# A change to a kernel

A Trainium2 kernel in raw Bass. Each change is traced through the code before it is run; then its result is given, and at the end why.

## The inputs

From the reference program:

~~~python
kernel_name = 'mk_decoder_postln_d1_seqx_r4_37e981'
~~~

The reference program's inputs, by name, type and shape:

~~~text
x: float32 [16, 128, 256]
ctx_512: float32 [16, 128, 128]
itok_BxS2xS_0_7: int32 [16, 128, 128]
L0_attn_W_q: float32 [512, 256]
L0_attn_W_k: float32 [512, 256]
L0_attn_W_v: float32 [256, 256]
L0_attn_W_alpha_w: float32 [512, 256]
L0_attn_W_alpha_b: float32 [512]
L0_attn_W_o: float32 [256, 256]
L0_xattn_proj_in: float32 [8, 512, 256]
L0_xattn_proj_out: float32 [8, 256, 512]
L0_ffn_w1_w: float32 [1024, 256]
L0_ffn_w1_s: float32 [1024]
L0_ffn_w2_w: float32 [1024, 256]
L0_ffn_w2_s: float32 [1024]
L0_ffn_h1_w: float32 [1024, 1024]
L0_ffn_h1_s: float32 [1024]
L0_ffn_h2_w: float32 [1024, 1024]
L0_ffn_h2_s: float32 [1024]
L0_ffn_w3_w: float32 [256, 1024]
L0_ffn_w3_s: float32 [256]
~~~

## The kernel

This version passes the check below. Parts that the changes do not touch are left out, as marked.

~~~python
import math
from contextlib import ExitStack
import numpy as np
import concourse.bass as bass
from concourse import mybir
F32 = mybir.dt.float32
F32R = mybir.dt.float32r
I32 = mybir.dt.int32
ALU = mybir.AluOpType
ACT = mybir.ActivationFunctionType
AX_X = mybir.AxisListType.X
RMAX = bass.bass_isa.ReduceOp.max
P = 128
B, S, D = 16, 128, 256
H, DH = 8, 64
HD = H * DH
E, DX = 8, 512
F = 1024
DC, XC, FC = D // P, DX // P, F // P
J = 4
G = B // J
N = J * S
WP = 3 * HD + D
WX = DC * DX + XC * D
WF = 2 * DC * F + 2 * FC * F + FC * D
# ... lines 26 to 33 left out
PIECES = WF // PIECE
assert S == P and B * H == P and WF % PIECE == 0 and PIECES == 2 * (2 * 8 + 6)
def decoder_kernel(nc, x, xT, wproj, wo, wv_rows, wo_rows, alpha_b, ctx, itok, wx, wffn, ffn_s, w3_s, out):
    with ExitStack() as stack:
        base = [16512]
        def region(nbytes):
            at = base[0]
            base[0] += nbytes
            return at
        def at(name, offset, shape, dt=F32):
            return nc.alloc_sbuf_tensor_at(name, [P, *shape], dt, offset=offset)
        def at_r(name, offset, shape):
            return at(name, offset, shape, F32R)
        def both(name, offset, shape):
            return at(name + "_r", offset, shape, F32R), at(name + "_f", offset, shape)
        def sem(name):
            return stack.enter_context(nc.semaphore(name))
        o_x, o_xh, o_xl = region(B * D * 4), region(B * D * 4), region(B * D * 4)
        o_w, o_ha, o_hb = region(WF * 4), region(2 * FC * N * 4), region(2 * FC * N * 4)
        x_tok = at("x_tok", o_x, [B, D])
        xT_hi = at_r("xT_hi", o_xh, [DC, B * S])
        xT_lo = at_r("xT_lo", o_xl, [DC, B * S])
        def small(name, shape, dt=F32):
            return at(name, region(-(-4 * math.prod(shape) // 32) * 32), shape, dt)
        gates, ident, scales, neq = small("gates", [B, E]), small("ident", [P]), small("scales", [4, FC]), small("neq", [PIECES])
# ... lines 59 to 69 stand in the diff
        wp_hi = at_r("wp_hi", o_w, [DC, WP])
        wp_lo, wp_raw = both("wp_lo", o_w + 14336, [DC, WP])
        wo_hi = at_r("wo_hi", o_w + 28672, [DC, D])
        wo_lo, wo_raw = both("wo_lo", o_w + 30720, [DC, D])
        u_sb = at("u_sb", o_w, [B, D])
        vT_hi = at_r("vT_hi", o_w + 32768, [DC, B * S])
        vT_lo = at_r("vT_lo", o_w + 49152, [DC, B * S])
        ctx_sb = at("ctx_sb", o_w + 65536, [B, S])
# ... lines 78 to 83 left out
        bT, aT, mT, decT, betT, eT, rT, BT, AT = (
            at(n, o_ha + 20480 + 512 * i, [S]) for i, n in enumerate(
                ["bT", "aT", "mT", "decT", "betT", "eT", "rT", "BT", "AT"]))
        b_tok, a_tok = at("b_tok", o_ha + 26112, [B, H]), at("a_tok", o_ha + 26624, [B, H])
        masked = at("masked", o_ha + 27136, [4, S])
        v_size, v_sizes = at("v_size", o_ha + 29184, [N]), at("v_sizes", o_ha + 31232, [G * DC])
        v_rows = at("v_rows", o_w + 32768, [B, D])
        r_now, v_now, n_now, raw_now, mx_now, sg_now, w_row = (
            at(n, o_w + 49152 + 1024 * i, [D]) for i, n in enumerate(
# ... lines 93 to 100 stand in the diff
        xf_hi, xf_wide = both("xf_hi", o_xh, [DC, N])
        xf_lo = at_r("xf_lo", o_xh + 4096, [DC, N])
        s3_b = at("s3_b", o_xh + 8192, [D])
        y_s = at("y_s", o_xh + 9216, [2, D])
        silu = at("silu", o_xl, [2, N])
        hf = at("hf", o_xl + 4096, [3, N])
        xn2 = at("xn2", o_xl + 10240, [J, D])
        ha_hi, ha_wide = both("ha_hi", o_ha, [FC, N])
# ... lines 109 to 111 left out
        bank = [stack.enter_context(nc.psum_tensor(f"bank{i}", [P, 512], F32)) for i in range(8)]
# ... lines 113 to 185 left out
        s_xn_ok = sem("xn_ok")
        s_xT_mm = sem("xT_mm")
        s_xThi_ok = sem("xThi_ok")
        s_xTlo_ok = sem("xTlo_ok")
        s_up_mm = sem("up_mm")
        s_relu_ok = sem("relu_ok")
# ... lines 192 to 203 stand in the diff
        s_f_mv = sem("f_mv")
        s_f_ve = sem("f_ve")
        s_f_rstd = sem("f_rstd")
        s_f_xn = sem("f_xn")
        s_f_keep = sem("f_keep")
        s_f_T = sem("f_T")
# ... lines 210 to 240 left out
        def steps(eng, step):
            with eng.Fori(0, G - 1) as g:
                step(g, True)
            step(G - 1, False)
        def pairs_of_experts(eng, body):
            with eng.Fori(1, E // 2 - 1) as p:
                body(p, False)
            body(E // 2 - 1, True)
# ... lines 249 to 254 stand in the diff
                sp_.dma_start(w_row[:, :], rows[bass.ds(i, 1), :].rearrange("o d -> (o d)").partition_broadcast(P)
                              ).then_inc(s_fall_rowin, 16)
        def step_path_dma(sp_):
            sp_.wait_ge(s_fall_x, 1)
            sp_.dma_start(x_tok[:, :, :], x.rearrange("b t d -> t b d")).then_inc(s_fall_x, 16)
            row_products_dma(sp_, wv_rows, 0)
# ... lines 261 to 263 left out
            with sp_.Fori(0, S) as t:
# ... lines 265 to 268 left out
                sp_.dma_start(r_dram[:, bass.ds(t, 1), :].rearrange("p o d -> p (o d)"), r_now[:, :]).then_inc(s_fall_rin, 16)
            sp_.wait_ge(s_fall_rin, 16 * S + 16)
            with sp_.Fori(0, B) as b:
                sp_.wait_ge(s_fall_sum, b + 1)
                sp_.dma_start(r_heads[:, :, :], r_dram[bass.ds(b * H, H)].rearrange("h t d -> t h d")).then_inc(s_fall_rin, 16)
            sp_.wait_ge(s_fall_sum, B + 1)
            row_products_dma(sp_, wo_rows, D + 1)
        def row_products(dve, dst, src, done):
            dve.sem_inc(s_fall_row, 1)
            with dve.Fori(0, D) as i:
                dve.wait_ge(s_fall_rowin, (done + i) * 16 + 16)
                for b in range(B):
                    last = dve.scalar_tensor_tensor(out=w_scratch[:, b], in0=src[:, b], scalar=1.0, in1=w_row[:, :], op0=ALU.mult, op1=ALU.mult,
                                                    accum_out=dst[:, b, bass.ds(i, 1)])
                last.then_inc(s_fall_row, 1)
            dve.wait_ge(s_fall_row, done // D * (D + 1) + D + 1)
        def step_path(dve):
            dve.wait_ge(s_u_out, B + 4)
            dve.sem_inc(s_fall_x, 1)
            dve.wait_ge(s_fall_x, 17)
            row_products(dve, v_rows, x_tok, 0)
            for b in range(B):
                dve.tensor_scalar(sgn[:, 0:D], v_rows[:, b], 0.0, 2 * EPS, ALU.is_ge, ALU.mult).then_inc(s_fall_sgn, 1)
                dve.wait_ge(s_fall_sgn, 2 * b + 1)
                dve.scalar_tensor_tensor(out=v_rows[:, b], in0=sgn[:, 0:D], scalar=EPS, in1=v_rows[:, b],
                                         op0=ALU.subtract, op1=ALU.add).then_inc(s_fall_sgn, 1)
                dve.wait_ge(s_fall_sgn, 2 * b + 2)
            dve.sem_inc(s_fall_step, 1)
            dve.sem_inc(s_fall_rin, 16)
            dve.sem_inc(s_fall_sum, 1)
            dve.memset(r_now[:, :], 0.0)
            with dve.Fori(0, S) as t:
# ... lines 301 to 320 left out
                dve.scalar_tensor_tensor(out=r_now[:, :], in0=sg_now[:, :], scalar=EPS, in1=raw_now[:, :],
                                         op0=ALU.mult, op1=ALU.add).then_inc(s_fall_r, 1)
                dve.wait_ge(s_fall_r, t + 1)
            with dve.Fori(0, B) as b:
                dve.wait_ge(s_fall_rin, 16 * S + 16 + 16 + b * 16)
                dve.tensor_reduce(v_rows[:, bass.ds(b, 1)].rearrange("p o d -> p (o d)"), r_heads[:, :, :].rearrange("p h d -> p d h"),
                                  AX_X, ALU.add).then_inc(s_fall_sum, 1)
# ... lines 328 to 332 left out
        def _(sp_):
# ... lines 334 to 362 left out
            def load_expert(e, expert, units):
                sp_.wait_ge(s_up_mm, units * XC)
                sp_.dma_start(wx_raw[:, e, IN], wx[bass.ds(expert, 1), :, IN].rearrange("e p w -> p (e w)")).then_inc(wx_in[e][0], 16)
                sp_.wait_ge(s_down_mm, (units + 2) * J)
                sp_.dma_start(wx_raw[:, e, OUT], wx[bass.ds(expert, 1), :, OUT].rearrange("e p w -> p (e w)")).then_inc(wx_in[e][1], 16)
            load_expert(0, 2, 7)
            def pair(p, last):
                for u in range(8):
                    if not last or u < 6:
                        for i in range(2):
                            n = ((p - 1) * 8 + u) * 2 + i
                            sp_.wait_ge(s_stage_used, n + 1)
                            sp_.dma_start(stage[:, i], wffn[:, bass.ds(n * PIECE, PIECE)]).then_inc(stage_in[i], 16)
                    if u == 0:
                        load_expert(1, p * 2 + 1, p * 8)
                    if u == 4 and not last:
                        load_expert(0, p * 2 + 2, p * 8 + 4)
            pairs_of_experts(sp_, pair)
            sp_.wait_ge(s_up_mm, E * G * XC)
            sp_.dma_start(s3_b[:, :], w3_s.partition_broadcast(P)).then_inc(s_s3_in, 16)
            sp_.wait_ge(s_wide_f, 1)
# ... lines 384 to 392 left out
            for t in range(B - J, B):
                sp_.wait_ge(s_e_xo, t + 1)
                sp_.dma_start(out[t], x_tok[:, t]).then_inc(s_out_done, 16)
            sp_.wait_ge(s_out_done, 16 * B)
        @block.gpsimd
        def _(pool):
            pool.memset(ident[:, :], 0.0).then_inc(s_const_ok, 1)
# ... lines 400 to 403 left out
            pool.affine_select(out=ident[:, :], in_=ident[:, :], compare_op=ALU.not_equal, fill=1.0, base=0,
                               pattern=[[-1, P]], channel_multiplier=1).then_inc(s_const_ok, 1)
# ... lines 406 to 410 left out
            def low_v(n, g, c):
                pool.wait_ge(s_vhi_ok, n + 1)
                cols = bass.ds(g * N, N)
                pool.tensor_tensor(vT_lo[:, c, cols], vp[:, c], vT_hi[:, c, cols].bitcast(F32), ALU.subtract).then_inc(s_vlo_ok, 1)
            for j in range(J):
                low_half(j)
            def project(g, first, last):
                for j in range(J):
# ... lines 419 to 427 left out
                    at = j - (2 if first else 1)
                    if last:
                        for c in range(DC if j == 1 else 0):
                            low_v(g * DC + c, g, c)
                    elif 0 <= at < DC:
                        low_v(g * DC + at, g, at)
                    elif not first and not last:
                        quarter = (g - 1) * 2 + j // 3
                        pool.wait_ge(s_wxhi_ok, quarter + 1)
# ... lines 437 to 444 stand in the diff
            def root(g):
                pool.wait_ge(s_ve_ok, g)
                pool.tensor_tensor(rstd[:, :], var_eps[:, :], neghalf[:, :], ALU.pow).then_inc(s_rstd_ok, 1)
            pool.wait_ge(s_ve_first, 1)
            pool.tensor_tensor(rstd[:, :], var_eps[:, :], neghalf[:, :], ALU.pow).then_inc(s_rstd_ok, 1)
            pool.wait_ge(s_again, 1)
# ... lines 451 to 472 stand in the diff
                if not last:
                    ln_rstd(s_f_ve, s_f_rstd, g + 2)
                for part in range(3 if last else 1):
                    ln_rstd(s_e_ve, s_e_rstd, g + 1 + part, (slice(0, 2), slice(2, 3), slice(3, 4))[part] if last else slice(0, J))
            with pool.If(wide < 1):
                groups(pool, ffn, True)
# ... lines 479 to 483 left out
        def _(act):
            act.dma_start(x0T[:, 0:1], xT[:, 0:1]).then_inc(s_x00_in, 16)
            act.dma_start(x0T[:, 1:J], xT[:, 1:J]).then_inc(s_x0T_in, 16)
            act.dma_start(bias_b[:, :], alpha_b.partition_broadcast(P)).then_inc(s_bias_in, 16)
            act.preload_act_table_set("natural_log_exp_and_others")
            act.sem_inc(s_q_out, 2)
            act.sem_inc(s_k_out, 2)
            act.sem_inc(s_vsize_ok, 2)
            act.sem_inc(s_u_out, 4)
            def high_half(t):
                tile = lambda x_: x_[:, bass.ds(t, 1)].rearrange("p o c s -> p (o c) s")
                act.activation(tile(xs_hi), tile(x0T), ACT.Copy).then_inc(s_xs_hi_ok, 1)
            def high_v(n, g, c):
                act.wait_ge(s_v_out, n + 3)
                act.activation(vT_hi[:, c, bass.ds(g * N, N)], vp[:, c], ACT.Copy).then_inc(s_vhi_ok, 1)
                act.wait_ge(s_vsize_ok, n + 2)
                act.activation(v_size[:, :], vp[:, c], ACT.Abs, accum_out=v_sizes[:, bass.ds(n, 1)]).then_inc(s_vsize_ok, 1)
            act.wait_ge(s_x00_in, 16)
            high_half(0)
            for n, name in enumerate("aqkv"):
                c0, cn = COLS[name]
                for c in range(DC):
                    act.wait_ge(s_wa_in if name == "a" and c == 0 else wp_in[n], 16)
                    act.activation(wp_hi[:, c, c0:c0 + cn], wp_raw[:, c, c0:c0 + cn], ACT.Copy).then_inc(s_wp_hi_ok, 1)
# ... lines 508 to 517 left out
            def exponential(t, r):
                act.wait_ge(s_abs_ok, t + 1)
                act.activation(sp[:, r], sp[:, r], ACT.Exp, scale=-1.0).then_inc(s_exp_ok, 1)
# ... lines 521 to 523 left out
            def project(g, first, last):
                for j in range(J):
# ... lines 526 to 536 left out
                    act.activation(q_sb[:, r], bank[r * 3 + 1][:, :], ACT.Copy).then_inc(s_q_out, 1)
# ... lines 538 to 542 left out
                    if j < J - 1 or not last:
                        act.wait_ge(s_k_mm, t + 1)
                        act.activation(k_sb[:, r], bank[r * 3 + 2][:, :], ACT.Copy).then_inc(s_k_out, 1)
# ... lines 546 to 548 left out
                    at = j - (2 if first else 1)
# ... lines 550 to 554 left out
                    elif not first and not last:
# ... lines 556 to 558 left out
                        act.activation(wx_hi[:, 0, a], wx_raw[:, 0, a], ACT.Copy).then_inc(s_wxhi_ok, 1)
                    if j == 0 and last:
                        act.wait_ge(s_wo_in, 16)
                        act.activation(wo_hi[:, :, :], wo_raw[:, :, :], ACT.Copy).then_inc(s_wo_hi_ok, 1)
            groups_behind(act, project)
            def expert_high(e, n, parts=range(4)):
                for c in parts:
# ... lines 566 to 568 left out
                    act.activation(wx_hi[:, e, a], wx_raw[:, e, a], ACT.Copy).then_inc(s_wxhi_ok, 1)
            for t in range(J):
                act.wait_ge(s_u_mm, t + 1)
                act.activation(u_sb[:, t], UBANK[t % 4][:, 0:D], ACT.Copy).then_inc(s_u_out, 1)
            act.wait_ge(s_tab_d, 2)
            act.activation(decT[:, :], decT[:, :], ACT.Exp).then_inc(s_tab_exp, 1)
            act.activation(betT[:, :], betT[:, :], ACT.Exp).then_inc(s_tab_exp, 1)
            for t in range(J, B):
                act.wait_ge(s_u_mm, t + 1)
                act.activation(u_sb[:, t], UBANK[t % 4][:, 0:D], ACT.Copy).then_inc(s_u_out, 1)
# ... lines 579 to 594 stand in the diff
                        else:
# ... lines 596 to 607 stand in the diff
                    act.activation(x_tok[:, bass.ds(n0 + j, 1)].rearrange("p o d -> p (o d)"), xn2[:, j], ACT.Copy).then_inc(s_f_keep, 1)
# ... lines 609 to 630 stand in the diff
                act.wait_ge(s_f_hf, count + 1 + 4)
                act.activation(ha_hi[:, m], hf[:, m % 3], ACT.Copy).then_inc(s_f_hi, 1)
            def ffn(g, last, exact):
                for n in range(3 * FC):
                    layer, m = divmod(n, FC)
                    if exact and n == FC:
                        high(g * FC + FC - 1, FC - 1)
                    act.wait_ge(s_f_mm, (g * 3 * FC + n) + 1)
                    if layer == 0:
                        act.wait_ge(s_f_hf, g * FC + m + 3)
                        act.activation(silu[:, m % 2], bank[2 * (m % 4)][:, :], ACT.Silu, scale=scales[:, 0, m:m + 1]).then_inc(s_f_silu, 1)
                        if exact and m > 0:
                            high(g * FC + m - 1, m - 1)
                    else:
                        b = bank[m % 4]
                        if exact:
                            scale = scales[:, 1 + layer, m:m + 1]
                            act.activation([hb_hi, ha_hi][layer - 1][:, m], b[:, :], ACT.Gelu, scale=scale).then_inc(s_f_hi, 1)
                            act.wait_ge(s_f_lo, g * 3 * FC + n + 1)
                            act.activation(hf[:, n % 3], b[:, :], ACT.Gelu, scale=scale).then_inc(s_l_out, 1)
                        else:
                            dst = [hb_wide, ha_wide][layer - 1]
                            act.activation(dst[:, m], b[:, :], ACT.Gelu, scale=scales[:, 1 + layer, m:m + 1]).then_inc(s_l_out, 1)
# ... lines 654 to 665 left out
        def _(pe):
            def product(dst, pairs, inc=None):
                for n, (a, b) in enumerate(pairs):
                    mm = pe.matmul(dst, a, b, start=(n == 0), stop=(n == len(pairs) - 1))
                if inc is not None:
                    mm.then_inc(inc, 1)
                return mm
            def three(a_hi, a_lo, b_hi, b_lo):
                return [(a_hi, b_hi), (a_hi, b_lo), (a_lo, b_hi)]
# ... lines 675 to 683 left out
            def project(t, n):
# ... lines 685 to 688 left out
                for c in range(DC):
                    for i, (x_, w_) in enumerate(((xs_hi, wp_hi), (xs_lo, wp_hi), (xs_hi, wp_lo))):
                        if t == 0:
                            pe.wait_ge(s_wp_lo_ok if i == 2 else s_wp_hi_ok, n * DC + c + 1)
                        mm = pe.matmul(bank[r * 3 + n][:, :], x_[:, t, c], w_[:, c, c0:c0 + cn],
                                       start=(c == 0 and i == 0), stop=(c == DC - 1 and i == 2))
                mm.then_inc((s_a_mm, s_q_mm, s_k_mm)[n], 1)
# ... lines 696 to 716 left out
            pe.wait_ge(s_v_out, G * DC + 2)
# ... lines 718 to 721 left out
            pe.transpose(bank[0][:, 0:P], a_tok[:, :, :].rearrange("p b h -> p (b h)"), ident[:, :]).then_inc(s_ba_T, 1)
            pe.wait_ge(s_b_red, B + 2)
            pe.transpose(bank[3][:, 0:P], b_tok[:, :, :].rearrange("p b h -> p (b h)"), ident[:, :]).then_inc(s_ba_T, 1)
# ... lines 725 to 727 left out
            pe.transpose(bank[0][:, P:2 * P], BT[:, :], ident[:, :]).then_inc(s_B_T, 1)
# ... lines 729 to 731 left out
            for i in range(3):
                mm = pe.transpose(bank[3][0:1, (i + 1) * P:(i + 1) * P + P], extremes[:, i:i + 1], ident[:, :])
            mm.then_inc(s_extremes_T, 1)
            for t in range(2 * J + 2, 4 * J):
                output(t)
            pe.wait_ge(s_c_ok, 1)
            for _ in range(IDLE):
                pe.matmul(bank[0][:, 0:P], ident[:, :], ident[:, :], start=True, stop=True)
            pe.wait_ge(s_u_out, B + 4)
# ... lines 741 to 748 stand in the diff
                    pe.wait_ge(s_wxlo_ok, expert * 4 + 2)
                wi_hi = wx_hi[:, e, IN].rearrange("p (c d) -> p c d", c=DC)
                wi_lo = wx_lo[:, e, IN].rearrange("p (c d) -> p c d", c=DC)
                if b < 2:
                    pe.wait_ge(s_hlo_ok, unit * XC + c + 1)
                a, cols = slice(c * P, c * P + P), (slice(g * N, g * N + N) if isinstance(g, int) else bass.ds(g * N, N))
                product(bank[b][:, :], [pair for i in range(DC) for pair in three(
# ... lines 756 to 771 stand in the diff
            for c in range(XC):
                up(0, 0, 0, c, 0, 4 + c)
            for n in range(2 * G):
                for c in range(XC):
                    if n % 2 == 0 and n < 2 * G - 2 and c == 2:
                        turned(n // 2 + 1)
                    e, g = ((n + 1) % 2, (n + 1) // 2) if n < 2 * G - 1 else (0, 0)
                    up(n + 1, e, g, c, e if n < 2 * G - 1 else 2, c % 2)
                    down(n, n % 2, n % 2, c, n % 2)
# ... lines 781 to 792 stand in the diff
                        elif not last:
                            up(p * 8 + 8, 0, 0, c, p * 2 + 2, c % 2)
                        down(p * 8 + u, u % 2, u // G, c, p * 2 + u // G)
            pairs_of_experts(pe, pair)
            pe.wait_ge(s_wide_f, 1)
            wide = pe.value_load(wide_flag[0:1, 0:1], min_val=0, max_val=1)
            W1, W2, H1, H2, W3 = 0, DC * F, 2 * DC * F, 2 * DC * F + FC * F, 2 * DC * F + 2 * FC * F
            def ffn(g, last, exact):
                wf = wf_hi if exact else wf_raw
                x_parts = [xf_hi, xf_lo] if exact else [xf_wide]
                a_parts = [ha_hi, ha_lo] if exact else [ha_wide]
                b_parts = [hb_hi, hb_lo] if exact else [hb_wide]
                pe.wait_ge(s_f_xlo if exact else s_f_xhi, g * J + J)
# ... lines 806 to 812 stand in the diff
                        pe.wait_ge(s_f_hf, g * FC + m + 1)
                        mm = product(bank[b][:, :], [(wf[:, o + c * F + m * P:o + c * F + m * P + P], part[:, c])
                                                     for c in range(DC) for part in x_parts])
                    mm.then_inc(s_f_mm, 1)
                for layer, (o, parts) in enumerate(((H1, a_parts), (H2, b_parts))):
                    for m in range(FC):
# ... lines 819 to 823 left out
                        for k in range(FC):
# ... lines 825 to 831 left out
                            for i, part in enumerate(parts):
                                mm = pe.matmul(bank[m % 4][:, :], wf[:, o + k * F + m * P:o + k * F + m * P + P], part[:, k],
                                               start=(k == 0 and i == 0), stop=(k == FC - 1 and i == len(parts) - 1))
                        mm.then_inc(s_f_mm, 1)
# ... lines 836 to 839 left out
                for pair in ((0, 1), (2,), (3,)) if last else ((0, 1), (2, 3)):
                    for k in range(FC):
                        if pair[0] == 0:
                            pe.wait_ge(s_f_lo, g * 3 * FC + 2 * FC + k + 4) if exact else pe.wait_ge(s_l_out, g * 2 * FC + FC + k + 1)
                        for j in pair:
                            a = slice(j * S, j * S + S)
                            for i, part in enumerate(a_parts):
                                mm = pe.matmul(bank[4 + j][:, 0:D], part[:, k, a], wf[:, W3 + k * D:W3 + k * D + D],
                                               start=(k == 0 and i == 0), stop=(k == FC - 1 and i == len(a_parts) - 1))
                            if k == FC - 1:
                                mm.then_inc(s_e_y, 1)
# ... lines 851 to 859 left out
        def _(dve):
            dve.sem_inc(s_al_out, 2)
            dve.sem_inc(s_v_out, 2)
            dve.sem_inc(s_b_red, 2)
            dve.sem_inc(s_qk_ok, 2)
            dve.sem_inc(s_sp_ok, 2)
# ... lines 866 to 875 left out
            def gate(b, e, scratch):
# ... lines 877 to 880 left out
            def a_sum(t, r):
                dve.wait_ge(s_ln_ok, t + 1)
                dve.scalar_tensor_tensor(out=sp[:, r], in0=al[:, r], scalar=0.0, in1=sp[:, r], op0=ALU.max,
                                         op1=ALU.add).then_inc(s_sp_sum, 1)
                dve.wait_ge(s_sp_sum, t + 1)
                dve.tensor_reduce(a_tok[:, bass.ds(t, 1)].rearrange("p o h -> p (o h)"), sp[:, r].rearrange("p (h d) -> p h d", h=H),
                                  AX_X, ALU.add).then_inc(s_sp_ok, 1)
# ... lines 888 to 900 left out
            def project(g, first, last):
                for j in range(J):
# ... lines 903 to 922 left out
                    at = j - (2 if first else 1)
# ... lines 924 to 935 left out
            def group_row(g, j):
                return x_tok[:, bass.ds(g * J + j, 1)].rearrange("p o d -> p (o d)")
            def norm_means(n0, stats, means, var):
                for j in range(J):
                    dve.wait_ge(stats, n0 + j + 1)
                    dve.sem_inc(s_bn_tick, 1)
                    dve.bn_aggr(mv[:, j], bn[:, j]).then_inc(means, 1)
                dve.wait_ge(means, n0 + J)
                dve.tensor_scalar(var_eps[:, :], mv[:, :, 1], LN_EPS, None, ALU.add).then_inc(var, 1)
# ... lines 945 to 947 left out
            def row_sum(g, j, added):
                t = g * J + j
                dve.wait_ge(s_u_out, t + 1 + 4)
                dve.scalar_tensor_tensor(out=group_row(g, j), in0=u_sb[:, bass.ds(t, 1)].rearrange("p o d -> p (o d)"),
                                         scalar=c_tok[:, bass.ds(t, 1)], in1=group_row(g, j), op0=ALU.mult, op1=ALU.add).then_inc(added, 1)
            def row_stats(g, j, added, stats):
                t = g * J + j
                dve.wait_ge(added, t + 1)
                dve.sem_inc(s_bn_tick, 1)
                dve.bn_stats(bn[:, j], group_row(g, j)).then_inc(stats, 1)
# ... lines 958 to 971 left out
            dve.tensor_tensor(decT[:, 1:S], decT[:, 1:S], mT[:, 1:S], ALU.subtract).then_inc(s_tab_d, 1)
# ... lines 973 to 983 left out
            dve.wait_ge(s_vsize_ok, G * DC + 2)
            dve.tensor_reduce(extremes[:, 1:2], v_sizes[:, :], AX_X, ALU.max).then_inc(s_extremes_ok, 1)
            dve.wait_ge(s_B_T, 1)
            dve.tensor_reduce(c_tok[:, :], bank[0][:, P:2 * P].rearrange("p (b h) -> p b h", h=H), AX_X, ALU.add).then_inc(s_c_ok, 1)
# ... lines 988 to 996 left out
            rows = bank[3][0:1, P:4 * P].rearrange("o (i n) -> o i n", i=3)
            dve.tensor_reduce(extreme[0:1, 0:2], rows[:, 0:2], AX_X, ALU.max)
            link(dve.tensor_reduce(extreme[0:1, 2:3], rows[:, 2], AX_X, ALU.min))
            dve.tensor_scalar(products[0:1, 0:1], extreme[0:1, 0:1], extreme[0:1, 1:2], None, ALU.mult)
            link(dve.tensor_scalar(products[0:1, 1:2], extreme[0:1, 2:3], VANISH, None, ALU.mult))
            dve.tensor_tensor(flag[0:1, :], products[0:1, 0:1], products[0:1, 1:2], ALU.is_gt).then_inc(s_flag_ok, 1)
            dve.wait_ge(s_flag_ok, 1)
# ... lines 1004 to 1010 stand in the diff
                dve.sem_inc(s_e_mul, 1)
                def norm_apply(row, dst, g, root, normed):
                    dve.wait_ge(root, g + 1)
                    for j in range(J):
# ... lines 1015 to 1033 stand in the diff
                    if c == XC - 1:
# ... lines 1035 to 1045 stand in the diff
                    for c in range(XC):
                        low(g * 2 + 2, 0, c, c % 2)
                        if further:
                            rows_added(g + 2, c)
                        gated(g * 2 + 1, g, c, 1)
                        if front:
                            for e in range(2):
                                gate((g + 1) * J + c, e, masked_late[:, c * 2 + e])
                norm_apply(lambda j: group_row(0, j), lambda j: group_row(0, j), 0, s_rstd_ok, s_xn_ok)
                dve.sem_inc(s_again, 1)
# ... lines 1056 to 1064 left out
                def take_piece(p, u, i):
                    n = ((p - 1) * 8 + u) * 2 + i
                    dve.wait_ge(stage_in[i], (n - i) * 8 + 16)
                    dve.tensor_copy(wf_hi[:, bass.ds(n * PIECE, PIECE)], stage[:, i]).then_inc(s_st_cmp, 1)
                    dve.wait_ge(s_st_cmp, n + 1)
                    dve.scalar_tensor_tensor(out=stage[:, i], in0=stage[:, i], scalar=1.0, in1=wf_hi[:, bass.ds(n * PIECE, PIECE)].bitcast(F32),
                                             op0=ALU.mult, op1=ALU.not_equal, accum_out=neq[:, bass.ds(n, 1)]).then_inc(s_stage_used, 1)
                def norm2_stats(n0):
                    for j in range(J):
                        dve.bn_stats(bn[:, j], x_tok[:, bass.ds(n0 + j, 1)].rearrange("p o d -> p (o d)")).then_inc(s_f_bn, 1)
                    norm_means(n0, s_f_bn, s_f_mv, s_f_ve)
                def norm2_apply(n0, g):
                    norm_apply(lambda j: x_tok[:, bass.ds(n0 + j, 1)].rearrange("p o d -> p (o d)"), lambda j: xn2[:, j], g, s_f_rstd, s_f_xn)
# ... lines 1078 to 1084 stand in the diff
                    for u in range(8):
                        for c in range(XC):
                            if u < 7 or not last:
# ... lines 1088 to 1094 stand in the diff
                                gate(u * 2 + c // 2, p * 2 + 2 + c % 2, masked_late[:, c])
# ... lines 1096 to 1108 stand in the diff
                dve.wait_ge(s_small_in, 16)
                def low_part(g, n):
                    layer, m = divmod(n, FC)
                    dve.wait_ge(s_f_hi, g * 3 * FC + n + 1)
                    dst, hi = [(ha_lo, ha_hi), (hb_lo, hb_hi), (ha_lo, ha_hi)][layer]
                    dve.tensor_tensor(dst[:, m], hf[:, n % 3], hi[:, m].bitcast(F32), ALU.subtract).then_inc(s_f_lo, 1)
                def ffn(g, last, exact):
# ... lines 1116 to 1138 left out
                    def summed(j):
                        t = g * J + j
                        dve.wait_ge(s_e_y, t + 1)
                        dve.tensor_tensor(y_s[:, j % 2], bank[4 + j][:, 0:D], s3_b[:, :], ALU.mult).then_inc(s_e_mul, 1)
                        dve.wait_ge(s_e_mul, t + 2)
                        row = x_tok[:, bass.ds(t, 1)].rearrange("p o d -> p (o d)")
                        dve.tensor_tensor(row, y_s[:, j % 2], row, ALU.add).then_inc(s_e_add, 1)
                        dve.wait_ge(s_e_add, t + 1)
                        dve.sem_inc(s_bn_tick, 1)
                        dve.bn_stats(bn[:, j], row).then_inc(s_e_bn, 1)
                    def means(part):
                        for j in part:
                            dve.wait_ge(s_e_bn, g * J + j + 1)
                            dve.sem_inc(s_bn_tick, 1)
# ... lines 1153 to 1155 left out
                        dve.tensor_scalar(var_eps[:, a], mv[:, a, 1], LN_EPS, None, ALU.add).then_inc(s_e_ve, 1)
                    def scaled(part, n):
                        dve.wait_ge(s_e_rstd, n)
                        for j in part:
                            dve.tensor_scalar(group_row(g, j), group_row(g, j), mv[:, j, 0:1], rstd[:, j:j + 1], ALU.subtract, ALU.mult).then_inc(s_e_xo, 1)
# ... lines 1161 to 1228 left out
~~~

## The check

Each version is built for the chip and then run in the instruction-level simulator with its race detector on. The run must end, and the outputs must be finite and agree with the reference within bounds. A version can fail by a data race, a semaphore race, a deadlock, NaN or inf, wrong values, a read of memory that it has not written, or a refusal by the build. The simulator fills memory that was never written with NaN and refuses most reads of bytes that still belong to an earlier tile.

## Change 1, to the kernel above

~~~diff
--- before.py
+++ after.py
@@ -59,11 +59,13 @@
         expert_no = small("expert_no", [E])
         bn, mv, var_eps = small("bn", [J, 6]), small("mv", [J, 2]), small("var_eps", [J])
         rstd, neghalf, rstd_again = small("rstd", [J]), small("neghalf", [J]), small("rstd_again", [J])
-        extremes, extreme, products = small("extremes", [3]), small("extreme", [3]), small("products", [2])
-        wide_col, wide_all = small("wide_col", [1]), small("wide_all", [1])
+        extreme_all = small("extremes", [8])
+        extremes, extreme, products = extreme_all[:, 0:3], extreme_all[:, 3:6], extreme_all[:, 6:8]
+        wide_col = small("wide_col", [1])
         c_tok = small("c_tok", [B])
         flag, wide_flag = small("flag", [1], I32), small("wide_flag", [1], I32)
         stage = small("stage", [2, PIECE])
+        right = small("right", [2, D])
         assert base[0] <= 229344
         xs_hi = at_r("xs_hi", o_xh, [B, DC, S])
         xs_lo, x0T = both("xs_lo", o_xl, [B, DC, S])
@@ -93,8 +95,9 @@
                 ["r_now", "v_now", "n_now", "raw_now", "mx_now", "sg_now", "w_row"]))
         r_heads = at("r_heads", o_w + 57344, [H, D])
         w_scratch = at("w_scratch", o_ha, [B, D])
-        wx_hi = at_r("wx_hi", o_hb, [2, WX])
-        wx_lo, wx_raw = both("wx_lo", o_hb + 2 * WX * 4, [2, WX])
+        wx_both = at_r("wx_both", o_hb, [2, 2, WX])
+        wx_hi, wx_lo = wx_both[:, 0], wx_both[:, 1]
+        wx_raw = at("wx_raw", o_hb + 2 * WX * 4, [2, WX])
         hx_hi = at_r("hx_hi", o_ha, [2, XC, N])
         hx_lo = at_r("hx_lo", o_ha + 2 * XC * N * 4, [2, XC, N])
         wf_hi, wf_raw = both("wf_hi", o_w, [WF])
@@ -192,12 +195,14 @@
         s_hlo_ok = sem("hlo_ok")
         s_down_mm = sem("down_mm")
         s_gated_ok = sem("gated_ok")
+        s_right_ok = sem("right_ok")
+        s_row_ok = sem("row_ok")
         s_wxhi_ok = sem("wxhi_ok")
         s_wxlo_ok = sem("wxlo_ok")
         s_stage_used = sem("stage_used")
         s_st_cmp = sem("st_cmp")
         s_wide_c = sem("wide_c")
-        s_wide_a = sem("wide_a")
+        s_wide_mm = sem("wide_mm")
         s_wide_f = sem("wide_f")
         s_raw_in = sem("raw_in")
         s_f_bn = sem("f_bn")
@@ -249,6 +254,13 @@
         IN, OUT = slice(0, DC * DX), slice(DC * DX, WX)
         COLS = {"q": (0, HD), "k": (HD, HD), "a": (2 * HD, HD), "v": (3 * HD, D)}
         UBANK = [bank[i] for i in (1, 2, 6, 7)]
+        DBANK = [bank[i] for i in (2, 3, 6, 7)]
+        def x_bank(g, j):
+            if isinstance(g, int) and g == 0:
+                return bank[4 + j][:, 0:D]
+            return bank[4 + j // 2][:, j % 2 * D:j % 2 * D + D]
+        def norm_bank(n0, j):
+            return bank[(0, 1, 4, 5)[j] if isinstance(n0, int) and n0 == 0 else 4 + j][:, 0:D]
         def row_products_dma(sp_, rows, done):
             with sp_.Fori(0, D) as i:
                 sp_.wait_ge(s_fall_row, done + i + 1)
@@ -437,8 +449,15 @@
                         a = bass.ds(quarter * (WX // 4), WX // 4)
                         pool.tensor_tensor(wx_lo[:, 0, a], wx_raw[:, 0, a], wx_hi[:, 0, a].bitcast(F32), ALU.subtract).then_inc(s_wxlo_ok, 1)
             groups_behind(pool, project)
-            def expert_low(e, n):
-                for c in range(4):
+            def ln_rstd(sem_in, sem_out, n, a=slice(0, J)):
+                pool.wait_ge(sem_in, n)
+                pool.tensor_tensor(rstd[:, a], var_eps[:, a], neghalf[:, a], ALU.pow).then_inc(sem_out, 1)
+            def right_added(unit, g, j):
+                pool.wait_ge(s_right_ok, unit * J + j + 5)
+                row = x_tok[:, g * J + j]
+                pool.tensor_tensor(row, right[:, j % 2], row, ALU.add).then_inc(s_row_ok, 1)
+            def expert_low(e, n, parts=range(4)):
+                for c in parts:
                     pool.wait_ge(s_wxhi_ok, n * 4 + c + 1)
                     a = slice(c * WX // 4, (c + 1) * WX // 4)
                     pool.tensor_tensor(wx_lo[:, e, a], wx_raw[:, e, a], wx_hi[:, e, a].bitcast(F32), ALU.subtract).then_inc(s_wxlo_ok, 1)
@@ -451,22 +470,32 @@
             pool.tensor_tensor(rstd_again[:, :], var_eps[:, :], neghalf[:, :], ALU.pow).then_inc(s_again_ok, 1)
             pool.wait_ge(s_xn_ok, J)
             expert_low(1, 1)
-            def step(g, front):
-                if front:
-                    root(g + 1)
-            steps(pool, step)
-            expert_low(0, 2)
+            def step(g, further, last):
+                for j in range(J):
+                    right_added(g * 2, g, j)
+                    if last and j == 0:
+                        expert_low(0, 2, (0, 1))
+                for j in range(J):
+                    if further and j == 2:
+                        root(g + 2)
+                    right_added(g * 2 + 1, g, j)
+                    if last and j == 0:
+                        expert_low(0, 2, (2, 3))
+            root(1)
+            for g in range(G):
+                step(g, g < G - 2, g == G - 1)
             def pair(p, last):
-                expert_low(1, p * 2 + 1)
-                if not last:
-                    expert_low(0, p * 2 + 2)
-            pairs_of_experts(pool, pair)
-            def ln_rstd(sem_in, sem_out, n, a=slice(0, J)):
-                pool.wait_ge(sem_in, n)
-                pool.tensor_tensor(rstd[:, a], var_eps[:, a], neghalf[:, a], ALU.pow).then_inc(sem_out, 1)
-            ln_rstd(s_f_ve, s_f_rstd, 1)
-            pool.wait_ge(s_wide_c, 1)
-            pool.partition_all_reduce(wide_all[:, :], wide_col[:, :], P, RMAX).then_inc(s_wide_a, 1)
+                for u in range(8):
+                    for j in range(J):
+                        right_added(p * 8 + u, u % G, j)
+                        if u in (2, 3) and j % 2 == 0:
+                            expert_low(1, p * 2 + 1, ((u - 2) * 2 + j // 2,))
+                        if u in (6, 7) and j % 2 == 0 and not last:
+                            expert_low(0, p * 2 + 2, ((u - 6) * 2 + j // 2,))
+                    if u == 5 and last:
+                        ln_rstd(s_f_ve, s_f_rstd, 1)
+            for p in range(1, E // 2):
+                pair(p, p == E // 2 - 1)
             pool.wait_ge(s_wide_f, 1)
             wide = pool.value_load(wide_flag[0:1, 0:1], min_val=0, max_val=1)
             def ffn(g, last, exact):
@@ -579,16 +608,25 @@
             expert_high(1, 1)
             def halves_x(g):
                 for j in range(J):
-                    act.wait_ge(s_xT_mm, g * J + j + 1)
-                    act.activation(xT_hi[:, :, bass.ds((g * J + j) * S, S)], bank[4 + j][:, 0:D].rearrange("p (c s) -> p c s", c=DC),
+                    act.wait_ge(s_xT_mm, g * J + (j if g == 0 else j // 2 * 2 + 1) + 1)
+                    act.activation(xT_hi[:, :, bass.ds((g * J + j) * S, S)], x_bank(g, j).rearrange("p (c s) -> p c s", c=DC),
                                    ACT.Copy).then_inc(s_xThi_ok, 1)
             def relu(unit, place, c, b):
                 act.wait_ge(s_up_mm, unit * XC + c + 1)
                 act.wait_ge(s_down_mm, (unit + 1) * J)
                 act.activation(hx_hi[:, place, c], bank[b][:, :], ACT.Relu).then_inc(s_relu_ok, 1)
+            def right_half(unit, g, j, expert):
+                act.wait_ge(s_gated_ok, unit * J + j + 5)
+                act.wait_ge(s_row_ok, unit * J + j + 3)
+                gate = gates[:, bass.ds(g * J + j, 1), bass.ds(expert, 1)].rearrange("p b e -> p (b e)")
+                act.activation(right[:, j % 2], DBANK[j][:, D:2 * D], ACT.Copy, scale=gate).then_inc(s_right_ok, 1)
             def step(g, front):
                 for c in range(XC):
                     relu(g * 2 + 1, 1, c, c % 2)
+                    if c > 0:
+                        right_half(g * 2, g, c - 1, 0)
+                    elif g > 0:
+                        right_half(g * 2 - 1, g - 1, J - 1, 1)
                     if c == 1:
                         if front:
                             halves_x(g + 1)
@@ -596,12 +634,18 @@
                             expert_high(0, 2, (0, 1))
                 for c in range(XC):
                     relu(g * 2 + 2, 0, c, c % 2)
+                    if c > 0:
+                        right_half(g * 2 + 1, g, c - 1, 1)
+                    else:
+                        right_half(g * 2, g, J - 1, 0)
                     if c == 1 and not front:
                         expert_high(0, 2, (2, 3))
+            act.sem_inc(s_right_ok, 4)
             halves_x(0)
             for c in range(XC):
                 relu(0, 0, c, 4 + c)
-            steps(act, step)
+            for g in range(G):
+                step(g, g < G - 1)
             def keep(n0):
                 for j in range(J):
                     act.wait_ge(s_f_xn, n0 + j + 1)
@@ -609,22 +653,27 @@
             def norm2_T(n0, exact, done=s_f_xhi):
                 for j in range(J):
                     act.wait_ge(s_f_T, n0 + j + 1)
-                    src = bank[4 + j][:, 0:D].rearrange("p (c s) -> p c s", c=DC)
+                    src = norm_bank(n0, j).rearrange("p (c s) -> p c s", c=DC)
                     dst = (xf_hi if exact else xf_wide)[:, :, j * S:j * S + S]
                     act.activation(dst, src, ACT.Copy).then_inc(done, 1)
             def pair(p, last):
                 for u in range(8):
-                    if u < 7 or not last:
-                        for c in range(XC):
+                    for c in range(XC):
+                        if u < 7 or not last:
                             relu(p * 8 + u + 1, (u + 1) % 2, c, c % 2)
+                        if u == 7 and last and c == 3:
+                            keep(0)
+                            norm2_T(0, True)
+                        if c > 0:
+                            right_half(p * 8 + u, u % G, c - 1, p * 2 + u // G)
+                        else:
+                            right_half(p * 8 + u - 1, (u - 1) % G, J - 1, p * 2 + (u - 1) // G)
                     if u == 1:
                         expert_high(1, p * 2 + 1)
                     if u == 5 and not last:
                         expert_high(0, p * 2 + 2)
-                    if u == 7 and last:
-                        keep(0)
-                        norm2_T(0, True)
             pairs_of_experts(act, pair)
+            right_half(E * G - 1, G - 1, J - 1, E - 1)
             act.wait_ge(s_wide_f, 1)
             wide = act.value_load(wide_flag[0:1, 0:1], min_val=0, max_val=1)
             def high(count, m):
@@ -741,8 +790,8 @@
             def turned(g):
                 for j in range(J):
                     pe.wait_ge(s_xn_ok, g * J + j + 1)
-                    pe.transpose(bank[4 + j][:, 0:P], x_tok[:, g * J + j, 0:P], ident[:, :])
-                    pe.transpose(bank[4 + j][:, P:2 * P], x_tok[:, g * J + j, P:2 * P], ident[:, :]).then_inc(s_xT_mm, 1)
+                    pe.transpose(x_bank(g, j)[:, 0:P], x_tok[:, g * J + j, 0:P], ident[:, :])
+                    pe.transpose(x_bank(g, j)[:, P:2 * P], x_tok[:, g * J + j, P:2 * P], ident[:, :]).then_inc(s_xT_mm, 1)
             def up(unit, e, g, c, expert, b):
                 if c == 0:
                     pe.wait_ge(s_xTlo_ok, g * J + J)
@@ -756,16 +805,21 @@
                     wi_hi[:, i, a], wi_lo[:, i, a], xT_hi[:, i, cols], xT_lo[:, i, cols])], s_up_mm)
             def down(unit, place, e, j, expert):
                 wo_h = wx_hi[:, e, OUT].rearrange("p (c d) -> p c d", c=XC)
-                wo_l = wx_lo[:, e, OUT].rearrange("p (c d) -> p c d", c=XC)
+                wo_hl = wx_both[:, :, e, OUT].rearrange("p h (c d) -> p h c d", c=XC)
                 if j == 0:
                     pe.wait_ge(s_wxlo_ok, expert * 4 + 4)
                 pe.wait_ge(s_gated_ok, unit * J + j + 1)
+                pe.wait_ge(s_right_ok, unit * J + j + 1)
                 a = slice(j * S, j * S + S)
                 for c in range(XC):
                     if j == 0:
                         pe.wait_ge(s_hlo_ok, unit * XC + c + 1 + 2)
-                    for i, (x_, w_) in enumerate(three(hx_hi[:, place, c, a], hx_lo[:, place, c, a], wo_h[:, c], wo_l[:, c])):
-                        mm = pe.matmul(bank[2 + j % 2][:, 0:D], x_, w_, start=(c == 0 and i == 0), stop=(c == XC - 1 and i == 2))
+                    if c > 0:
+                        pe.matmul(DBANK[j][:, 0:D], hx_lo[:, place, c, a], wo_h[:, c], start=False, stop=False)
+                    mm = pe.matmul(DBANK[j][:, :].rearrange("p (h d) -> p h d", h=2), hx_hi[:, place, c, a], wo_hl[:, :, c],
+                                   start=(c == 0), stop=(c == XC - 1))
+                    if c == 0:
+                        pe.matmul(DBANK[j][:, 0:D], hx_lo[:, place, c, a], wo_h[:, c], start=False, stop=False)
                 mm.then_inc(s_down_mm, 1)
             pe.sem_inc(s_down_mm, 2 * J)
             turned(0)
@@ -781,12 +835,16 @@
             def norm2_T(n0):
                 for j in range(J):
                     pe.wait_ge(s_f_xn, n0 + j + 1)
-                    pe.transpose(bank[4 + j][:, 0:P], xn2[:, j, 0:P], ident[:, :])
-                    pe.transpose(bank[4 + j][:, P:2 * P], xn2[:, j, P:2 * P], ident[:, :]).then_inc(s_f_T, 1)
+                    pe.transpose(norm_bank(n0, j)[:, 0:P], xn2[:, j, 0:P], ident[:, :])
+                    pe.transpose(norm_bank(n0, j)[:, P:2 * P], xn2[:, j, P:2 * P], ident[:, :]).then_inc(s_f_T, 1)
             def pair(p, last):
                 for u in range(8):
                     for c in range(XC):
+                        if u == 6 and last and c == 2:
+                            pe.wait_ge(s_wide_c, 1)
+                            pe.matmul(bank[5][0:1, 0:1], wide_col[:, :], wide_col[:, :], start=True, stop=True).then_inc(s_wide_mm, 1)
                         if u == 7 and last and c == 2:
+                            pe.wait_ge(s_wide_f, 1)
                             norm2_T(0)
                         if u < 7:
                             up(p * 8 + u + 1, (u + 1) // G, (u + 1) % G, c, p * 2 + (u + 1) // G, c % 2)
@@ -806,7 +864,8 @@
                 for m in range(FC):
                     r = 2 * (m % 4)
                     if m == 1:
-                        pe.wait_ge(s_gated_ok, B * E + 2)
+                        pe.wait_ge(s_gated_ok, B * E + 4)
+                        pe.wait_ge(s_right_ok, B * E + 4)
                     if m == 2:
                         pe.wait_ge(s_e_mul, g * J + 1)
                     for o, b in ((W1, r), (W2, r + 1)):
@@ -1004,7 +1063,8 @@
             stepwise = dve.value_load(flag[0:1, 0:1], min_val=0, max_val=1)
             def rest():
                 dve.sem_inc(s_hlo_ok, 2)
-                dve.sem_inc(s_gated_ok, 2)
+                dve.sem_inc(s_gated_ok, 4)
+                dve.sem_inc(s_row_ok, 4)
                 dve.sem_inc(s_stage_used, 2)
                 dve.sem_inc(s_f_hf, 4)
                 dve.sem_inc(s_f_lo, 3)
@@ -1015,19 +1075,20 @@
                         dve.tensor_scalar(dst(j), row(j), mv[:, j, 0:1], rstd[:, j:j + 1], ALU.subtract, ALU.mult).then_inc(normed, 1)
                 def halves_x(g):
                     for j in range(J):
-                        dve.wait_ge(s_xThi_ok, g * J + j + 1)
+                        dve.wait_ge(s_xThi_ok, g * J + (j if isinstance(g, int) and g == 0 else j // 2 * 2 + 1) + 1)
                         cols = bass.ds((g * J + j) * S, S)
-                        dve.tensor_tensor(xT_lo[:, :, cols], bank[4 + j][:, 0:D].rearrange("p (c s) -> p c s", c=DC),
+                        dve.tensor_tensor(xT_lo[:, :, cols], x_bank(g, j).rearrange("p (c s) -> p c s", c=DC),
                                           xT_hi[:, :, cols].bitcast(F32), ALU.subtract).then_inc(s_xTlo_ok, 1)
                 def low(unit, place, c, b):
                     dve.wait_ge(s_relu_ok, unit * XC + c + 1)
                     dve.scalar_tensor_tensor(out=hx_lo[:, place, c], in0=bank[b][:, :], scalar=0.0, in1=hx_hi[:, place, c].bitcast(F32),
                                              op0=ALU.max, op1=ALU.subtract).then_inc(s_hlo_ok, 1)
-                def gated(unit, g, j, expert):
+                def gated(unit, g, j, expert, back=J):
                     dve.wait_ge(s_down_mm, unit * J + j + 1 + 2 * J)
                     dve.wait_ge(s_gated_ok, unit * J + j + 1)
+                    dve.wait_ge(s_row_ok, unit * J + j + 1 + J - back)
                     gate = gates[:, bass.ds(g * J + j, 1), bass.ds(expert, 1)].rearrange("p b e -> p (b e)")
-                    dve.scalar_tensor_tensor(out=group_row(g, j), in0=bank[2 + j % 2][:, 0:D], scalar=gate, in1=group_row(g, j),
+                    dve.scalar_tensor_tensor(out=group_row(g, j), in0=DBANK[j][:, 0:D], scalar=gate, in1=group_row(g, j),
                                              op0=ALU.mult, op1=ALU.add).then_inc(s_gated_ok, 1)
                 def rows_added(g, c):
                     residual(g, c, s_res_ok, s_bn_ok)
@@ -1035,11 +1096,11 @@
                         norm_means(g * J, s_bn_ok, s_mv_ok, s_ve_ok)
                 def step(g, front, further):
                     for c in range(XC):
+                        if c == 2 and front:
+                            halves_x(g + 1)
                         low(g * 2 + 1, 1, c, c % 2)
                         if c == 0 and front:
                             norm_apply(lambda j: group_row(g + 1, j), lambda j: group_row(g + 1, j), g + 1, s_rstd_ok, s_xn_ok)
-                        if c == 2 and front:
-                            halves_x(g + 1)
                         gated(g * 2, g, c, 0)
                         for e in range(2, 4):
                             gate(g * J + c, e, masked_late[:, c * 2 + e - 2])
@@ -1078,7 +1139,7 @@
                 def norm2_low(n0):
                     for j in range(J):
                         dve.wait_ge(s_f_xhi, n0 + j + 1)
-                        src = bank[4 + j][:, 0:D].rearrange("p (c s) -> p c s", c=DC)
+                        src = norm_bank(n0, j).rearrange("p (c s) -> p c s", c=DC)
                         cols = slice(j * S, j * S + S)
                         dve.tensor_tensor(xf_lo[:, :, cols], src, xf_hi[:, :, cols].bitcast(F32), ALU.subtract).then_inc(s_f_xlo, 1)
                 def pair(p, last):
@@ -1088,7 +1149,7 @@
                                 low(p * 8 + u + 1, (u + 1) % 2, c, c % 2)
                             if u == 7 and c == 3 and last:
                                 norm2_low(0)
-                            gated(p * 8 + u, u % G, c, p * 2 + u // G)
+                            gated(p * 8 + u, u % G, c, p * 2 + u // G, B)
                             if c < 2 and (not last or u < 6):
                                 take_piece(p, u, c)
                             if not last:
@@ -1096,13 +1157,15 @@
                         if u == 5 and last:
                             dve.wait_ge(s_stage_used, PIECES + 2)
                             dve.tensor_reduce(wide_col[:, :], neq[:, :], AX_X, ALU.max).then_inc(s_wide_c, 1)
+                            dve.wait_ge(s_row_ok, (p * 8 + 5) * J + 4)
                             norm2_stats(0)
                         if u == 6 and last:
                             norm2_apply(0, 0)
-                            dve.wait_ge(s_wide_a, 1)
-                            dve.tensor_scalar(wide_flag[:, :], wide_all[:, :], 0.0, None, ALU.is_gt).then_inc(s_wide_f, 1)
+                            dve.wait_ge(s_wide_mm, 1)
+                            dve.tensor_scalar(wide_flag[0:1, :], bank[5][0:1, 0:1], 0.0, None, ALU.is_gt).then_inc(s_wide_f, 1)
                 pairs_of_experts(dve, pair)
-                dve.wait_ge(s_gated_ok, B * E + 2)
+                dve.wait_ge(s_gated_ok, B * E + 4)
+                dve.wait_ge(s_row_ok, B * E + 4)
                 dve.wait_ge(s_wide_f, 1)
                 wide = dve.value_load(wide_flag[0:1, 0:1], min_val=0, max_val=1)
                 dve.wait_ge(s_s3_in, 16)
~~~

### Trace

1. Hunks in order.
- Smalls: `extremes`, `extreme`, `products` become views of one [8] tensor; `wide_all` goes; `right` [2, D] is new.
- `wx_both` [2, 2, WX] replaces `wx_hi`/`wx_lo`; `wx_raw` stands alone.
- Semaphores `s_right_ok`, `s_row_ok` and `s_wide_mm` arrive; `s_wide_a` goes.
- `DBANK` = banks 2, 3, 6, 7; `x_bank` and `norm_bank` are new.
- Pool: `ln_rstd` moves up, `right_added` is added, loops are unrolled, roots are shifted, the all-reduce is dropped.
- ACT: `right_half` is added, `halves_x` waits change.
- PE: `down` uses one 512-wide matmul plus one 256-wide matmul; a 1x1 matmul gives the flag.
- DVE: `gated` takes `back`, waits on `s_row_ok`; `halves_x` moves before `low`; the flag is read from bank 5.

2. Does it fit? WF = 4096+16384+2048 = 22528, so PIECE = 512. Large regions: 16512 + 49152 + 90112 + 65536 = 221312. Smalls: gates 512, ident 512, scales 128, neq 192, expert_no 32, bn/mv/var_eps 96+32+32, three rstd-like 96, extremes 32, wide_col 32, c_tok 64, flags 64, stage 4096, right 2048: 7968. Total 229280, below the asserted 229344 by 64 bytes. It fits because merging three tensors saved 64 and `wide_all` saved 32.

3. Does `wx_both` keep the addresses? Half 0 spans 2*WX*4 bytes at `o_hb`; half 1 starts at `o_hb + 2*WX*4`, where `wx_raw` also lies. This is the old layout. `wo_hl[:, :, c]` is [P, 2, 256], 512 moving columns, and the output is one whole bank, the limit the Trainium skill gives for a matmul output.

4. Does the accumulation give the right sum? At c=0 the wide hi matmul has `start=True` and clears and writes all 512 columns; then lo*hi adds to columns 0:256. For c=1..3 lo comes first, then hi, the last with stop. Left = hi*hi + lo*hi, right = hi*lo. One group per bank, so no other start clears its bits. The sum of both halves is the former three products.

5. Who orders the row updates? Write k = unit*4+j. `gated` raises `s_gated_ok` (4 beforehand), `right_half` waits k+5, so gated k is complete. `right_added` waits `s_right_ok` k+5, so right k is ready. The next `gated` on the row: with back=J it waits k+1, that is real count k-3, so index k-4 has been added: unit 2g before unit 2g+1, same row. With back=B it waits k-11, real k-15, so k-16 is done: the same group four units earlier. For unit 11 (group 3) that is unit 7, its last one; for unit 8 it is unit 4, later than unit 1. All row pairs are closed.

6. Is `right` reused safely? `right_half` k waits `s_row_ok` k+3, real k-1, so add k-2 is complete, the last reader of slot j%2. Yes.

7. PSUM conflicts in DBANK? DVE reads columns 0:256 and ACT columns 256:512 of one bank, which would collide if simultaneous. `act.wait_ge(s_gated_ok, unit * J + j + 5)` puts ACT after DVE. PE's `down` waits both semaphores at k+1, real k-3, so both readers of k-4, the same bank, are finished. Banks 6 and 7 first hold x transposes and `up(0)` output; `down(0, j=0)` waits `s_hlo_ok` up to 6, all four lows of unit 0. UBANK readers are covered by `pe.wait_ge(s_u_out, B + 4)`.

8. `x_bank` for g >= 1 puts two j in one bank. Can ACT read bank 4 while PE writes j=1? ACT waits `g*J + j//2*2+1 + 1`, both transposes of the pair. DVE waits the same pair of ACT copies. Before `turned(2)`, PE has passed `s_xTlo_ok` for group 1 in `up(2, ..)`. Before `turned(1)` at n=0, c=2, `down(0, 0)` waited for the lows that read banks 4 and 5. Groups with a register index take the nonzero branch, and those are g+1 >= 1.

9. Deadlock in the first steps? PE at n=2g, c=2 transposes g+1, needing norm_apply from DVE c=0, needing root(g+1). Pool issues root(g+1) before `right_added(2g-1, 2)`; its input comes from DVE c=3 of step g-1, which needs only row adds through (2g-2, 3) or (2g-1-4.., ) order already issued. Correction in plain counts: gated(2g-1, 2), ahead of it, needs add (2g-2, 2), earlier on Pool. Root order 1, 2, 3 is kept. ACT `halves_x(g+1)` follows `right_half(2g, 0)`, which needs gated(2g, 0) from DVE c=0 and add (2g-1, 2), whose input is an earlier ACT instruction. DVE `halves_x` at c=2 then proceeds. No cycle.

10. Weights. Pool in step 3 runs `expert_low(0, 2, (0, 1))` after add (6, 0); ACT issues that high half after `right_half(6, 0)`. Parts 2, 3 follow add (7, 0) and ACT's `right_half(7, 0)`. In a pair, `up(p*8+4)` needs parts 0, 1, on Pool after adds (p*8+2, 0) and (p*8+2, 2); PE has issued `down(p*8+2, 3)` by then. `down(p*8+4, 0)` needs parts 2, 3, after add (p*8+3, 2), whose `right_half` follows relu(p*8+4, 3); that `up` is earlier on PE. u = 6, 7 repeat this for the next expert. The hidden waits in `expert_high` are unchanged lines and not judged.

11. Last pair, p=3. DVE after u=5 waits `s_row_ok` 29*4+4: unit 28's adds complete, group 0's last. Add (28, 3) needs ACT u=5, c=0, already reachable. Pool's `ln_rstd` stands after add (29, 3), which needs ACT u=6, c=0, relu(31, 0), and not the norm. DVE supplies `s_f_ve` without ACT's u=6. The rest of Pool then runs on.

12. The flag. PE waits `s_wide_c` at u=6, c=2, then sums squares of per-partition maxima into bank 5; positive exactly when any is nonzero. DVE reads it and writes only `wide_flag[0:1]`; every shown load reads `[0:1, 0:1]`. PE waits `s_wide_f` before transposing into bank 5. Banks 0 and 1 are free then, since `down(31, 0)` waited for all lows of unit 31.

13. ACT u=7: keep and norm2_T precede `right_half(31, 2)`; PE's norm2_T precedes `down(31, 2)`, and DVE's `norm2_low` precedes `gated(31, 3)`. Each needs only gated up to (31, 1), so the chain moves. keep writes rows 0..3, whose adds ended before the stats. The trailing `right_half(31, 3)` brings `s_right_ok` to 132, which ffn awaits.

14. ffn, m=0 writes banks 0 and 1, read by norm2_T and norm2_low: the exact branch waits `s_f_xlo` 4, covering both. In `ffn` the inexact branch waits `s_f_xhi`, with its reload lines left out; it runs only for weights that f32r does not hold, and the separate scale inputs suggest it is not taken.

15. Semaphore preloads: `s_row_ok` gets 4 from DVE before any Pool add can exist, since adds follow gated. ACT raises `s_right_ok` itself. No wait has two possible sources. Copy with a [P, 1] scale is an ordinary ACTIVATE operand.

16. Weighing: nothing found on the executed path. The riskiest new access is the Pool add into `x_tok` beside DVE's update, closed by `dve.wait_ge(s_row_ok, unit * J + j + 1 + J - back)`. The residual risk is the inexact branch and unseen lines. The forecast is a pass.

Verdict before the run: it passes the check (chance of passing: 84 in 100).

### Result

The version passed the check. It also gave the right result on a Trainium2 chip.

## Why change 1 passed

A near version failed with a data race:

~~~text
PsumBankConflict: PSUM bank conflict (core 0): DVE READ(bank4) and the earlier Activation READ(bank4) both use PSUM bank 4, partitions 0-31, and nothing orders them: the earlier instruction is Activation instruction #162 and engine DVE is only synchronized with Activation instructions through #161.
Prior Instruction I-1536 : ACT Activation wait:S[xT_mm]>=6 out=[dt.float32r@xT_hi_50_set+640:[[4096, 128], [2048, 2], [1, 128]]] in=[dt.float32@bank4_set+256:[[512, 128], [1, 256]], 0, 1, 0] func=ActivationFunctionType.Copy  update:S[xThi_ok]++1
[cut]
~~~

From that version to this one:

~~~diff
--- before.py
+++ after.py
@@ -1076,5 +1076,5 @@
                 def halves_x(g):
                     for j in range(J):
-                        dve.wait_ge(s_xThi_ok, g * J + j + 1)
+                        dve.wait_ge(s_xThi_ok, g * J + (j if isinstance(g, int) and g == 0 else j // 2 * 2 + 1) + 1)
                         cols = bass.ds((g * J + j) * S, S)
                         dve.tensor_tensor(xT_lo[:, :, cols], x_bank(g, j).rearrange("p (c s) -> p c s", c=DC),
~~~

The easiest place to break is the new packing in `x_bank`: for group 1 and later, rows j and j+1 (j even) share a bank, `bank[4 + j // 2][:, j % 2 * D:j % 2 * D + D]`. ACT and DVE both read that bank. The Trainium skill (PSUM) says two engines on one bank and quadrant at once collide, reads against reads and disjoint columns included. DVE must therefore stay out until ACT has copied both rows.

The line that ensures this is `dve.wait_ge(s_xThi_ok, g * J + (j if isinstance(g, int) and g == 0 else j // 2 * 2 + 1) + 1)`. For g=1 it waits 6, 6, 8, 8.

The near version waited `g * J + j + 1`, so 5 for j=0. Its message shows an ACT copy at `bank4_set+256` with `wait:S[xT_mm]>=6`: group 1, j=1, whose increment takes `s_xThi_ok` to 6. DVE was ordered only through Activation #161, likely the j=0 copy, so DVE's read, likely j=0 (the message does not name it), was unordered with #162.

Before the change each row had its own bank, `bank[4 + j][:, 0:D]`, and the same per-row wait sufficed. Group 0 keeps that layout and wait. The PE side is closed by ACT's wait on both transposes of the pair.

The trace in hindsight. The forecast was right. Step 8 decided it: "DVE waits the same pair of ACT copies" is the wait that the near version lacked.

Step 5 is false in "the same group four units earlier" for units 8 to 10: unit 4 is group 2 while unit 8 is group 0. Its bound still covers unit 1, group 0's last before unit 8, and likewise units 3 and 5 for units 9 and 10.

Step 13 is false in "Each needs only gated up to (31, 1)": on DVE `norm2_low(0)` stands after gated (31, 2). The chain still moves, since `down(31, 2)` does not wait for it.

Step 14 guessed that the inexact branch is not taken, with its reload lines left out; the pass settles only the path that ran. Step 10 also left the unprinted waits of `expert_high` unjudged.

To carry over. When a change packs two tiles that had separate PSUM banks into one, on the same partitions, recount every reader's wait: where the other engine goes on to the second tile without waiting for the second engine, as ACT does here, the second engine may read the first tile only after the other engine has finished with both.
